# A change to a kernel

A Trainium2 kernel in raw Bass. Each change is traced through the code before it is run; then its result is given, and at the end why.

## The inputs

From the reference program:

~~~python
kernel_name = 'mk_perceiver_d1_seqx_r2_65d88d'
~~~

The reference program's inputs, by name, type and shape:

~~~text
x: float32 [1, 512, 512]
ctx_1024: float32 [1, 8192, 512]
L0_xattn_Wq: float32 [512, 1024]
L0_xattn_bq: float32 [1024]
L0_xattn_Wk: float32 [512, 1024]
L0_xattn_bk: float32 [1024]
L0_xattn_Wv: float32 [512, 1024]
L0_xattn_bv: float32 [1024]
L0_xattn_Wo: float32 [1024, 512]
L0_xattn_bo: float32 [512]
L0_attn_norm1_w: float32 [512]
L0_attn_norm2_w: float32 [512]
L0_attn_in_proj_w: float32 [2048, 512]
L0_attn_conv_w: float32 [1024, 1, 4]
L0_attn_conv_b: float32 [1024]
L0_attn_x_proj_w: float32 [64, 1024]
L0_attn_dt_proj_w: float32 [1024, 32]
L0_attn_dt_proj_b: float32 [1024]
L0_attn_A_log: float32 [1024, 16]
L0_attn_D: float32 [1024]
L0_attn_out_proj_w: float32 [512, 1024]
L0_attn_w1: float32 [2048, 512]
L0_attn_w3: float32 [2048, 512]
L0_attn_w2: float32 [512, 2048]
L0_ffn_router_w: float32 [16, 512]
L0_ffn_gate_up_w: float32 [16, 512, 1024]
L0_ffn_down_w: float32 [16, 512, 512]
L0_ffn_shared_gate_w: float32 [1024, 512]
L0_ffn_shared_up_w: float32 [1024, 512]
L0_ffn_shared_down_w: float32 [512, 1024]
~~~

## The kernel

This version passes the check below. Parts that the changes do not touch are left out, as marked.

~~~python
import math
import numpy as np
import concourse.bass as bass
from concourse import mybir
from contextlib import ExitStack
F32 = mybir.dt.float32
F16 = mybir.dt.float16
ALU = mybir.AluOpType
ACT = mybir.ActivationFunctionType
AX = mybir.AxisListType
P = 128
T = 512
D = 512
TT = T // P
DC = D // P
SA = 16.0
SW = 256.0
class Chain:
    def __init__(self, eng, sem):
        self.eng, self.sem, self.n = eng, sem, 0
# ... lines 21 to 25 left out
    def done(self, ins):
        self.inc(ins)
        self.wait()
# ... lines 29 to 38 left out
    def ps(self, name, shape, dt=F32):
        return self.ctx.enter_context(self.nc.psum_tensor(f"{self.prefix}_{name}", shape, dt))
    def sem(self, name):
        self.sems.append(self.nc.alloc_semaphore(f"{self.prefix}_{name}"))
        return self.sems[-1]
# ... lines 44 to 52 left out
NCK = S // CK
# ... lines 54 to 58 left out
def latent_queries(nc, keep, x, wq, bq, wk, wv, bk, ctxT, q_dram):
    with ExitStack() as ctx:
        m = Space(nc, ctx, "lq")
        N = NH * DH
# ... lines 63 to 67 left out
        wh, wl = (m.sb(n, [P, DC, N], F16) for n in ("wh", "wl"))
# ... lines 69 to 78 left out
        wh_ready, wl_ready, own_dve = m.sem("wh_ready"), m.sem("wl_ready"), m.sem("own_dve")
# ... lines 80 to 113 left out
        def _(act):
            def split(n):
                w, cols = halves[n]
# ... lines 117 to 129 left out
            for j in range(PAIRS):
# ... lines 131 to 133 left out
                nc.scalar.activation(qf[:, j % 4, :], qp[:, j % 4, :], ACT.Identity, bias=bqs[:, j:j + 1],
                                     scale=1.0 / SW).then_inc(qf_ready, 1)
# ... lines 136 to 140 left out
        def _(dve):
            own = Chain(dve, own_dve)
            def split(n):
                w, cols = halves[n]
# ... lines 145 to 172 left out
        def _(pe):
# ... lines 174 to 177 left out
            for j in range(PAIRS):
# ... lines 179 to 182 left out
                cols = slice(j * P, (j + 1) * P)
# ... lines 184 to 188 left out
SCORE = 1.0 / (SA * SA * 8)
BURSTS = (18, 36, 54, 71, 88, 105, 122, 139, 156, 173, 190)
def context_keys_values(nc, keep, ctxT, kd, vd, m_dram, mrow, m_out, wpack, wsplit):
    with ExitStack() as ctx:
# ... lines 193 to 216 left out
        first_ready, mr_ready, negm_ready, mt_ready, mrow_ready = (
            m.sem(n) for n in ("first_ready", "mr_ready", "negm_ready", "mt_ready", "mrow_ready"))
# ... lines 219 to 230 left out
        def _(sp):
# ... lines 232 to 241 left out
            def chunk(g, par, i, tiles, more):
                if more or g in (0, NCK - 3):
                    sp.wait_ge(ch_ready, g + 1)
                    sp.wait_ge(cl_ready, g + 1)
                    sp.dma_start(cf[par][:, :, :], ctx_v[:, :, bass.ds(g * CK + 2 * CK, CK)]).then_inc(c_in[par], 16)
# ... lines 247 to 268 left out
            last = NCK // 2 - 2
# ... lines 270 to 278 left out
        def _(pool):
            def chunk(g, par, uses, i, tiles):
                nxt = 1 - par
                for n in range(8):
                    after = n == 1 and (i is not None or g == 0)
# ... lines 284 to 305 left out
        def _(act):
            def chunk(g, par, uses, i, tiles):
                act.wait_ge(k_out[par], 64 * (uses + 1))
                act.wait_ge(v_out[par], 16 * (uses + 1))
                for n in range(8):
                    act.wait_ge(k_ready, PAIRS * g + n + 1)
                    act.wait_ge(kl_ready, PAIRS * g + n + 1)
                    nc.scalar.activation(kf[:, n % 4, :], kp[:, :], ACT.Identity,
                                         bias=bks[:, n:n + 1], scale=1.0 / SW).then_inc(kf_ready, 1)
                    act.wait_ge(kf_ready, PAIRS * g + n + 1 + 2)
                    nc.scalar.activation(ksh[par][:, n, :], kf[:, n % 4, :], ACT.Copy).then_inc(kh_ready, 1)
# ... lines 317 to 319 left out
                    nc.scalar.activation(vf[:, n % 4, :], vp[:, :], ACT.Copy, scale=1.0 / SW).then_inc(vf_ready, 1)
                    act.wait_ge(vf_ready, VT * g + n + 1 + 2)
                    nc.scalar.activation(
                        vs[par][:, half * 8:(half + 1) * 8, kt, 0:DH],
                        vf[:, n % 4, :].rearrange("p (h d) -> p h d", d=DH), ACT.Copy).then_inc(vh_ready, 1)
                    if n == 0 and (i is not None or g == 0):
# ... lines 326 to 329 left out
                        nc.scalar.activation(ch[nxt][:, :, :], cf[nxt][:, :, :], ACT.Copy,
                                             scale=SA).then_inc(ch_ready, 1)
                        act.wait_ge(ch_ready, g + 2)
                        nc.scalar.activation(cf[nxt][:, :, :], cf[nxt][:, :, :], ACT.Copy,
                                             scale=SA).then_inc(cs_ready, 1)
                    if n in tiles:
# ... lines 336 to 338 left out
                        nc.scalar.activation(th[e][:, :], tf[e][:, :], ACT.Copy, scale=SW).then_inc(th_ready, 1)
                        act.wait_ge(th_ready, i * TW + e + 1)
                        nc.scalar.activation(tf[e][:, :], tf[e][:, :], ACT.Copy, scale=SW).then_inc(ts_ready, 1)
            chunks(act, chunk)
            act.wait_ge(mt_ready, 1)
            nc.scalar.activation(mrow[:, :], kp[0:NH * TT, 0:P], ACT.Copy).then_inc(mrow_ready, 1)
# ... lines 345 to 347 left out
        def _(dve):
# ... lines 349 to 369 left out
            def chunk(g, par, uses, i, tiles):
                for n in range(8):
                    for burst, at in enumerate(BURSTS):
                        if 24 * n < at <= 24 * n + 24:
                            maxima(g, tiles_of(burst))
                            if isinstance(g, int) and g == NCK - 1 and burst == 5:
                                dve.wait_ge(s1_max, g * PAIRS * TT + 2)
                                nc.vector.reduce_max(mr[:, :], mx[:, 0:g * NH * TT].rearrange("p (c n) -> p n c", c=g),
                                                     AX.X).then_inc(first_ready, 1)
# ... lines 379 to 381 left out
            dve.wait_ge(first_ready, 1)
# ... lines 383 to 388 left out
        def _(pe):
# ... lines 390 to 405 left out
            def chunk(g, par, uses, i, tiles):
                def units(at, bank, pairs, done):
                    for k in range(12):
                        if at + k + 1 in BURSTS:
                            scores_free(g, tiles_of(BURSTS.index(at + k + 1)))
                        last = product(nc, bank, pairs[k:k + 1], start=(k == 0), stop=(k == 11))
                        if k == 11:
                            last.then_inc(done, 1)
# ... lines 414 to 417 left out
                for n in range(8):
                    pe.wait_ge(kf_ready, PAIRS * g + n + 2)
                    cols = slice(n * P, (n + 1) * P)
# ... lines 421 to 424 left out
                    tok, cols = slice(kt * P, (kt + 1) * P), slice(half * 512, (half + 1) * 512)
# ... lines 426 to 435 left out
RING = 8
# ... lines 437 to 443 left out
NST = 3
# ... lines 445 to 448 left out
def attention(nc, keep, x, q_dram, m_dram, m_out, kd, vd, sums, r_dram, bv, bo, n1w, wsplit, xs_dram):
    with ExitStack() as ctx:
# ... lines 451 to 480 left out
        own_dve, consts, vec_in, small_in = m.sem("own_dve"), m.sem("consts"), m.sem("vec_in"), m.sem("small_in")
# ... lines 482 to 487 left out
        QK = S // NQ
# ... lines 489 to 495 left out
        def _(sp):
            def load_keys(n, q):
                cols = slice(q * QK, (q + 1) * QK)
                for k, s, at in ((k_cur, 0, 0), (k_cur, 1, DH), (k_one, 0, 0)):
                    sp.dma_start(k[at:at + DH, cols],
                                 kd[s].rearrange("d h n -> d (h n)")[:, bass.ds(n * S + q * QK, QK)]).then_inc(k_in[q], 16)
            def load_values(n, q):
                sp.dma_start(vs[:, q * 2 * QP:(q + 1) * 2 * QP, :].rearrange("p k c -> p (k c)"),
                             vd.rearrange("h p s -> p h s")[:, bass.ds(n, 1), q * QK:(q + 1) * QK]
# ... lines 505 to 514 left out
            sp.dma_start(bob, bo.partition_broadcast(P)).then_inc(small_in, 16)
# ... lines 516 to 524 left out
            def store(j, e):
                h = 2 * j + e
                sp.wait_ge(acc_read, 2 * h + 4)
                sp.dma_start(sums[:, bass.ds(h * T, T)],
# ... lines 529 to 531 left out
            def factors(j):
                sp.wait_ge(o_out, j * 96 + 144)
                sp.dma_start(dn, sums.rearrange("n (j p c) -> j p n c", p=P, c=8)[bass.ds(j, 1)]
                             .rearrange("o p n c -> p (o n) c")).then_inc(dn_in, 16)
                sp.wait_ge(r_ready, j + 1)
                sp.dma_start(r_dram.rearrange("(j p c) -> j p c", p=P, c=8)[bass.ds(j, 1)]
                             .rearrange("o p c -> p (o c)"), dn[:, 0, :]).then_inc(r_out, 16)
                sp.wait_ge(r_out, j * 16 + 16)
                for e in range(2):
                    sp.dma_start(rb[e * DH:(e + 1) * DH, :],
                                 r_dram[bass.ds(j * (2 * T) + e * T, T)].partition_broadcast(DH)).then_inc(rb_in, 16)
# ... lines 543 to 554 left out
            sp.dma_start(xs, x.rearrange("(t p) d -> p t d", p=P)).then_inc(small_in, 16)
# ... lines 556 to 560 left out
        def _(pool):
            own = Chain(pool, const_ready)
            own.done(nc.gpsimd.memset(ones[:, :], 1.0))
            for first, end in zip(CONST_PAIRS, CONST_PAIRS[1:] + (HP,)):
                cols = slice(first * 2 * P, end * 2 * P)
                own.done(nc.gpsimd.memset(k_one[DH:P, cols], 0.0))
                own.done(nc.gpsimd.memset(k_one[DH:DH + 1, cols], ONE_K))
# ... lines 568 to 601 left out
        def _(act):
            def hi(h, s):
# ... lines 604 to 606 left out
                nc.scalar.activation(ph[:, s % RING, :, :], pf[:, s % FULL, :, :], ACT.Copy).then_inc(ph_ready, 1)
            def pair(h, s):
# ... lines 609 to 611 left out
                nc.scalar.activation(pf[:, s % FULL, :, :], st[:, s % HP % NST, :, :], ACT.Exp,
                                     scale=SCORE).then_inc(pf_ready, 1)
                if s and (s - 1) % 8 not in DVE_HI:
                    hi(h, s - 1)
            def high(j):
                act.wait_ge(s_ready, j + 1)
                nc.scalar.activation(oh[:, bass.ds(j, 1), :].rearrange("p o t -> p (o t)"), a0, ACT.Identity,
                                     bias=bvs[:, bass.ds(j, 1)]).then_inc(oh_ready, 1)
# ... lines 620 to 627 left out
            for c in range(DC):
                act.wait_ge(hT_ready, c + 1)
                nc.scalar.activation(keep.hh[:, c, :], hT[c], ACT.Copy, scale=nws[:, c:c + 1]).then_inc(hh_ready, 1)
        @block.vector
        def _(dve):
            own = Chain(dve, own_dve)
# ... lines 634 to 660 left out
            def reciprocals(j):
                dve.wait_ge(dn_in, j * 16 + 16)
                for e in range(1, 4):
                    nc.vector.tensor_tensor(dn[:, 0, :], dn[:, 0, :], dn[:, e, :], ALU.add).then_inc(own_dve, 1)
                    dve.wait_ge(own_dve, j * 4 + e)
                nc.vector.reciprocal(dn[:, 0, :], dn[:, 0, :]).then_inc(r_ready, 1)
                nc.vector.tensor_tensor(a0, a0, a1, ALU.add).then_inc(own_dve, 1)
            def scale(j):
                dve.wait_ge(rb_in, j * 32 + 32)
                dve.wait_ge(own_dve, j * 4 + 4)
                nc.vector.tensor_tensor(a0, a0, rb, ALU.mult).then_inc(s_ready, 1)
            def low(j):
                dve.wait_ge(oh_ready, j + 1)
                nc.vector.scalar_tensor_tensor(ol[:, bass.ds(j, 1), :].rearrange("p o t -> p (o t)"), a0,
                                               bvs[:, bass.ds(j, 1)], oh[:, bass.ds(j, 1), :].rearrange("p o t -> p (o t)"),
                                               ALU.add, ALU.subtract).then_inc(ol_ready, 1)
            pair_turns(dve, pair, end, {SUMS_AT: reciprocals, SCALE_AT: scale, LOW_AT: low}, scaled)
            reciprocals(PAIRS - 1)
            scale(PAIRS - 1)
            low(PAIRS - 1)
            own.n = 4 * PAIRS
            dve.wait_ge(small_in, 32)
# ... lines 683 to 685 left out
            for t in range(TT):
                dve.wait_ge(y_ready, t + 1)
                own.done(nc.vector.scalar_tensor_tensor(keep.x1[:, t, :], yp[t], UNSCALE, xs[:, t, :],
# ... lines 689 to 709 left out
            for c in range(DC):
                dve.wait_ge(hh_ready, c + 1)
                nc.vector.scalar_tensor_tensor(keep.hl[:, c, :], hT[c], nws[:, c:c + 1], keep.hh[:, c, :],
                                               ALU.mult, ALU.subtract).then_inc(hl_ready, 1)
        @block.tensor
        def _(pe):
            def values(h, d):
# ... lines 717 to 726 left out
                for s in step:
                    for e in range(2):
                        for c in range(2):
                            to = slice(e * DH + c * 32, e * DH + (c + 1) * 32)
# ... lines 731 to 733 left out
                for s in step:
                    if s == 0:
                        pe.wait_ge(acc_read, h * 2 + 2)
                    for n, (p, half) in enumerate((p, half) for p in (ph, pl) for half in range(2)):
                        last = nc.tensor.matmul(acc[n * 32:(n + 1) * 32, 1, :], ones[:, :], p[:, s % RING, half, :],
                                                start=(s == 0), stop=(s == HP - 1), tile_position=(0, n * 32))
                    last.then_inc(pv_done, 1)
            def scores(h, ahead, w):
# ... lines 742 to 751 left out
                elif not isinstance(g, int) or g >= NST:
                    pe.wait_ge(pf_ready, g - NST + 1)
                q = bass.ds((h + ahead) * T, T)
                for e in range(2):
                    tile = slice((2 * w + e) * P, (2 * w + e + 1) * P)
                    nc.tensor.matmul(st[:, w % NST, e, :], k_cur[:, tile], qh[:, q], start=True, stop=False)
                    last = nc.tensor.matmul(st[:, w % NST, e, :], k_one[:, tile], ql[:, q], start=False, stop=True)
                last.then_inc(st_ready, 1)
# ... lines 760 to 771 left out
            for j in range(PAIRS):
                pe.wait_ge(ol_ready, j + 1)
                for t in range(TT):
                    tok = slice(t * P, (t + 1) * P)
                    last = product(nc, yp[t], three(oh[:, j, tok], ol[:, j, tok], woh[:, j, :], wol[:, j, :]),
                                   start=(j == 0), stop=(j == PAIRS - 1))
                    if j == PAIRS - 1:
                        last.then_inc(y_ready, 1)
# ... lines 780 to 782 left out
            for c in range(DC):
                for t in range(TT):
                    last = nc.tensor.transpose(hT[c][:, t * P:(t + 1) * P], h_rows[:, t, c * P:(c + 1) * P], ident[:, :])
                last.then_inc(hT_ready, 1)
# ... lines 787 to 798 left out
UNSCALE = 1.0 / (SA * SW)
# ... lines 800 to 805 left out
def row_factor(nc, dve, own, src, st, mv, var, sd, rs, tmp, var_ready, sd_ready, n, eps, rms, rows_in=None):
# ... lines 807 to 828 left out
def transpose_rows(nc, src, dst, ident, ready):
    for c in range(DC):
        for t in range(TT):
            last = nc.tensor.transpose(dst[:, c, t * P:(t + 1) * P], src[:, t, c * P:(c + 1) * P], ident[:, :])
        last.then_inc(ready, 1)
def product(nc, out, pairs, start=True, stop=True):
    for n, (a, b) in enumerate(pairs):
        last = nc.tensor.matmul(out, a, b, start=(start and n == 0), stop=(stop and n == len(pairs) - 1))
    return last
def three(ah, al, bh, bl):
    return [(ah, bh), (ah, bl), (al, bh)]
DI = 1024
DIC = DI // P
DS = 16
# ... lines 843 to 848 stand in the diff
            .rearrange("p (n t) -> p n t", t=T) for q in range(PASSES)]
def mamba_inputs(nc, keep, convw, convb, dtb, a_log, dskip, xd_dram, wsplit):
    with ExitStack() as ctx:
        m = Space(nc, ctx, "mi")
        wh, wl = (keep.big[i].rearrange("p (c n) -> p c n", c=DC) for i in (2, 3))
        sh, sl = (m.sb(n, [P, WC], F16) for n in ("sh", "sl"))
        xp = m.sb("xp", [P, DIC, T + 3])
        cw, cb, db = m.sb("cw", [P, DIC, 4]), m.sb("cb", [P, DIC]), m.sb("db", [P, DIC])
        xih, xil = keep.yh, keep.yl
        xd = m.sb("xd", [2 * DS + DR, T])
        dtw = m.sb("dtw", [3 * DR, DI], F16)
        ds = m.sb("ds", [3 * DR, T], F16)
# ... lines 861 to 871 stand in the diff
        d_ready, pre_ready, abs_ready, exp_ready, ln_ready = (
            m.sem(n) for n in ("d_ready", "pre_ready", "abs_ready", "exp_ready", "ln_ready"))
# ... lines 874 to 887 stand in the diff
                sp.dma_start(dtw[n * DR:(n + 1) * DR, :], wsplit[s][0:DR, W.SMALL[0], at:at + DI]).then_inc(dtw_in, 16)
            sp.dma_start(al[:, :, :], a_log).then_inc(al_in, 16)
            sp.dma_start(keep.dk[:, :], dskip).then_inc(al_in, 16)
            sp.wait_ge(xd_read, 1)
            sp.dma_start(xd_dram, xd[DR:DR + 2 * DS, :]).then_inc(xd_out, 16)
            sp.wait_ge(xd_out, 16)
            for q, dst in enumerate(scan_rows(keep, 0)):
                sp.dma_start(dst, xd_dram[q * HN:(q + 1) * HN, :].partition_broadcast(P)).then_inc(next_in, 16)
            sp.wait_ge(next_in, 16 * PASSES)
        @block.gpsimd
        def _(pool):
            nc.gpsimd.memset(xp[:, :, 0:3], 0.0).then_inc(pad, 1)
            nc.gpsimd.memset(keep.zero[:, :], 0.0)
# ... lines 901 to 930 stand in the diff
                nc.scalar.activation(soft[:, c, :], pre[:, c, :], ACT.Abs).then_inc(abs_ready, 1)
            for half in halves:
                act.wait_ge(abs_ready, half.stop)
                nc.scalar.activation(soft[:, half, :], soft[:, half, :], ACT.Exp, scale=-1.0).then_inc(exp_ready, 1)
            for part in parts:
                act.wait_ge(exp_ready, 1 + part.start // (DIC // 2))
# ... lines 937 to 942 stand in the diff
            def low(c):
# ... lines 944 to 955 stand in the diff
                        own.done(ins)
                ins.then_inc(conv_ready, 1)
                if f:
                    low(f - 1)
            low(DIC - 1)
            dve.wait_ge(dh_ready, 1)
            nc.vector.scalar_tensor_tensor(ds[2 * DR:3 * DR, :], xd[0:DR, :], SA, ds[0:DR, :], ALU.mult,
# ... lines 963 to 970 stand in the diff
                nc.vector.scalar_tensor_tensor(pre[:, half, :], pre[:, half, :], 0.0, soft[:, half, :],
                                               ALU.max, ALU.add).then_inc(delta_ready, 1)
            dve.wait_ge(delta_ready, 1)
            nc.vector.tensor_tensor(keep.u[:, :], pre[:, 0, :], keep.xin[:, 0, :], ALU.mult)
            dve.wait_ge(a_ready, 1)
            nc.vector.tensor_scalar(keep.aneg[:, :, :], keep.aneg[:, :, :], -1.0, None, ALU.mult)
        @block.tensor
# ... lines 978 to 1007 stand in the diff
        bb, cc = (scan_rows(keep, first) for first in (0, 2))
        aneg, dk, u, ident, zero = keep.aneg, keep.dk, keep.u, keep.ident, keep.zero
        RB, RC, RS = 3, 3, 2
        b = [m.sb(f"b{i}", [P, HN, T]) for i in range(RB)]
        hc = [m.sb(f"hc{i}", [P, HN, T]) for i in range(RC)]
        xk = m.sb("xk", [P, 2, T])
        y = m.sb("y", [P, 2, T])
        hs = m.ps("hs", [P, RS, HN, T])
        yp = m.ps("yp", [P, T])
        op = m.ps("op", [P, TT - 1, D])
# ... lines 1018 to 1024 stand in the diff
        c_in = [m.sem(f"c_in{q}") for q in range(PASSES)]
        w_in = m.sem("w_in")
        y_ready, yh_ready, yl_ready = (m.sem(n) for n in ("y_ready", "yh_ready", "yl_ready"))
        block = ctx.enter_context(nc.Block())
        passes = [(f, q) for f in range(DIC) for q in range(PASSES)]
# ... lines 1030 to 1043 left out
        def _(sp):
            for q in range(PASSES):
                sp.dma_start(cc[q], xd_dram[DS + q * HN:DS + (q + 1) * HN, :].partition_broadcast(P)).then_inc(c_in[q], 16)
# ... lines 1047 to 1049 left out
        def _(pool):
# ... lines 1051 to 1058 left out
                nc.gpsimd.tensor_tensor(keep.yl[:, f, :], y[:, f % 2, :], keep.yh[:, f, :],
                                        ALU.subtract).then_inc(yl_ready, 1)
            for i, (f, q) in enumerate(passes):
                if q == 0 and f:
                    pool.wait_ge(b_ready, i - 1)
                    nc.gpsimd.tensor_tensor(u[:, :], keep.delta[:, f, :], keep.xin[:, f, :], ALU.mult).then_inc(u_ready, 1)
# ... lines 1065 to 1070 stand in the diff
                if i >= RB - 1 and (i - RB + 1) % PASSES in POOL_OUT:
                    output(i - RB + 1)
                if q == 5 and f:
                    low(f - 1)
            for i in range(NP - RB + 1, NP):
                if i % PASSES in POOL_OUT:
# ... lines 1077 to 1079 left out
        def _(act):
            def high(f):
                act.wait_ge(y_ready, f + 1)
                nc.scalar.activation(keep.yh[:, f, :], y[:, f % 2, :], ACT.Copy).then_inc(yh_ready, 1)
            for i, (f, q) in enumerate(passes):
                if i >= RS:
                    wait_states(act, i - RS)
                nc.scalar.activation(hs[:, i % RS, :, 0], zero[:, :], ACT.Copy)
                for n in range(HN):
                    s = q * HN + n
                    last = nc.scalar.activation(hs[:, i % RS, n, 1:], keep.delta[:, f, 1:], ACT.Exp,
                                                scale=aneg[:, f, s:s + 1])
                last.then_inc(da_ready, 1)
                if q == 0:
                    if f >= 2:
                        act.wait_ge(summed, PASSES * (f - 2) + 1)
                    nc.scalar.activation(xk[:, f % 2, :], keep.xin[:, f, :], ACT.Copy,
# ... lines 1097 to 1107 stand in the diff
                                               ALU.mult).then_inc(y_ready, 1)
            for i, (f, q) in enumerate(passes):
                h = hs[:, i % RS, :, :]
                flat = h.rearrange("p n t -> p (n t)")
                if i:
                    dve.wait_ge(b_ready, i)
                else:
                    nc.vector.tensor_tensor(b[0][:, :, :], u[:, :].unsqueeze(1).to_broadcast([P, HN, T]),
                                            bb[0], ALU.mult).then_inc(first_ready, 1)
                    dve.wait_ge(first_ready, 1)
# ... lines 1118 to 1129 left out
                if q == 0 and f:
                    gate(f - 1)
            gate(DIC - 1)
            for t in range(TT):
                dve.wait_ge(o_ready, t + 1)
                nc.vector.scalar_tensor_tensor(keep.a[:, t, :], tiles[t], UNSCALE, keep.a[:, t, :],
                                               ALU.mult, ALU.add)
        @block.tensor
        def _(pe):
            def out_proj(j, ts):
                pe.wait_ge(yl_ready, j + 1)
                for t in ts:
                    tok = slice(t * P, (t + 1) * P)
                    last = product(nc, tiles[t], three(keep.yh[:, j, tok], keep.yl[:, j, tok], wh[:, j, :], wl[:, j, :]),
                                   start=(j == 0), stop=(j == DIC - 1))
                    if j == DIC - 1:
                        last.then_inc(o_ready, 1)
            for i, (f, q) in enumerate(passes):
# ... lines 1148 to 1153 left out
                for n in range(HN):
                    last = nc.tensor.matmul(yp[:, :], ident[:, :], hc[i % RC][:, n, :],
                                            start=False, stop=(q == PASSES - 1 and n == HN - 1))
                last.then_inc(summed, 1)
# ... lines 1158 to 1166 left out
def load_gates(eng, keep, wsplit, cols, sem):
    for n, at in enumerate((W.W1[0], W.W3[0])):
        for s in range(2):
            eng.dma_start(keep.big[2 * n + s].rearrange("p (c n) -> p c n", c=DC)[:, :, cols],
                          wsplit[s][:, at:at + DC, cols]).then_inc(sem, 16)
def second_norm(nc, keep, n2w, wsplit):
    with ExitStack() as ctx:
# ... lines 1174 to 1177 left out
        hT = m.ps("hT", [P, DC, T])
        next_in, n_in, own_dve, made = (m.sem(n) for n in ("next_in", "n_in", "own_dve", "made"))
# ... lines 1180 to 1184 left out
        def _(sp):
            sp.dma_start(nw[:, :], n2w).then_inc(n_in, 16)
            load_gates(sp, keep, wsplit, slice(0, DF // 2), next_in)
# ... lines 1188 to 1192 left out
        def _(act):
# ... lines 1194 to 1196 left out
            for c in range(DC):
                act.wait_ge(hT_ready, c + 1)
                nc.scalar.activation(keep.hh[:, c, :], hT[:, c, :], ACT.Copy, scale=nws[:, c:c + 1]).then_inc(hh_ready, 1)
        @block.vector
        def _(dve):
            own = Chain(dve, own_dve)
# ... lines 1203 to 1209 left out
            for c in range(DC):
                dve.wait_ge(hh_ready, c + 1)
                nc.vector.scalar_tensor_tensor(keep.hl[:, c, :], hT[:, c, :], nws[:, c:c + 1], keep.hh[:, c, :],
# ... lines 1213 to 1219 left out
EH = 512
EHC = EH // P
# ... lines 1222 to 1228 left out
def gated_mlp(nc, keep, wsplit, gate_up, down):
    with ExitStack() as ctx:
# ... lines 1231 to 1237 left out
        parts = (slice(0, TT - 1), slice(TT - 1, TT))
        gp, up = m.ps("gp", [P, 2, T]), m.ps("up", [P, 2, T])
        op = m.ps("op", [P, TT, D])
        w_in, w2_in, own_dve = m.sem("w_in"), m.sem("w2_in"), m.sem("own_dve")
# ... lines 1242 to 1247 left out
        def _(sp):
            load_gates(sp, keep, wsplit, slice(DF // 2, DF), w_in)
# ... lines 1250 to 1255 left out
        def _(act):
            for f in range(DFC):
# ... lines 1258 to 1260 left out
                nc.scalar.activation(sg[:, f % 2, :], gp[:, f % 2, :], ACT.Silu, scale=UNSCALE).then_inc(sg_ready, 1)
                if f:
                    act.wait_ge(mf_ready, f)
                    nc.scalar.activation(mh[:, f - 1, :], mf[:, (f - 1) % 2, :], ACT.Copy).then_inc(mh_ready, 1)
            act.wait_ge(mf_ready, DFC)
            nc.scalar.activation(mh[:, DFC - 1, :], mf[:, (DFC - 1) % 2, :], ACT.Copy).then_inc(mh_ready, 1)
            act.wait_ge(next_in, 32)
            nc.scalar.activation(ex.gh[0], ex.gf[0], ACT.Copy, scale=SW).then_inc(next_h, 1)
# ... lines 1269 to 1272 left out
        def _(dve):
            own = Chain(dve, own_dve)
# ... lines 1275 to 1277 left out
            for f in range(DFC):
# ... lines 1279 to 1283 left out
                nc.vector.scalar_tensor_tensor(mf[:, f % 2, :], up[:, f % 2, :], SA * UNSCALE, sg[:, f % 2, :],
# ... lines 1285 to 1293 left out
            for n, ts in enumerate(parts):
                for t in range(ts.start, ts.stop):
                    dve.wait_ge(o_ready, t + 1)
                    own.done(nc.vector.scalar_tensor_tensor(keep.x1[:, t, :], op[:, t, :], UNSCALE, keep.x1[:, t, :],
# ... lines 1298 to 1308 left out
        def _(pe):
            for f in range(DFC):
                cols = slice(f * P, (f + 1) * P)
# ... lines 1312 to 1315 left out
                product(nc, gp[:, f % 2, :], [p for c in range(DC) for p in
                                              three(w1h[:, c, cols], w1l[:, c, cols], keep.hh[:, c, :], keep.hl[:, c, :])]
# ... lines 1318 to 1320 left out
                product(nc, up[:, f % 2, :], [p for c in range(DC) for p in
                                              three(w3h[:, c, cols], w3l[:, c, cols], keep.hh[:, c, :], keep.hl[:, c, :])]
                        ).then_inc(u_ready, 1)
            pe.wait_ge(w2_in, 32)
            for t in range(TT):
                tok = slice(t * P, (t + 1) * P)
                for j in range(DFC):
                    if t == 0:
                        pe.wait_ge(ml_ready, j + 1)
                    last = product(nc, op[:, t, :], three(mh[:, j, tok], ml[:, j, tok], w2h[:, j, :], w2l[:, j, :]),
                                   start=(j == 0), stop=(j == DFC - 1))
                last.then_inc(o_ready, 1)
# ... lines 1333 to 1335 left out
def experts(nc, keep, xs_dram, ys_dram, wsplit, gate_up, down, out):
    with ExitStack() as ctx:
# ... lines 1338 to 1345 left out
        ident16, before, ones = (m.sb(n, [P, P], F16) for n in ("ident16", "before", "ones"))
# ... lines 1347 to 1355 left out
        number, done, whose = m.sb("number", [P, OVER]), m.sb("done", [P, OVER, NE]), m.sb("whose", [P, OVER])
# ... lines 1357 to 1366 left out
        gp, up = m.ps("gp", [P, 2, T]), m.ps("up", [P, 2, T])
        op = m.ps("op", [P, TT, D])
# ... lines 1369 to 1381 left out
        own_dve = m.sem("own_dve")
# ... lines 1383 to 1393 left out
        def own_slot(e):
            return slice(e * P, (e + 1) * P)
# ... lines 1396 to 1398 left out
        def _(sp):
# ... lines 1400 to 1410 left out
            def load_gates_up(w):
# ... lines 1412 to 1416 left out
                sp.dma_start(gf[w % 3], gates_of[:, bass.ds(e, 1), :, :].rearrange("p o c n -> p (o c) n")
                             ).then_inc(g_in[w % 3], 16)
            def load_down(w):
# ... lines 1420 to 1422 left out
                sp.dma_start(df[w % 3], downs_of[:, bass.ds(e, 1), :, :].rearrange("p o c n -> p (o c) n")
# ... lines 1424 to 1486 left out
        def _(act):
            def split_down(w, p):
                cs = slice(2 * p, 2 * p + 2)
                nc.scalar.activation(dh[w % 2][:, cs, :], df[w % 3][:, cs, :], ACT.Copy, scale=SW).then_inc(dh_ready, 1)
            def split_gates(w, cs):
# ... lines 1492 to 1494 left out
                for c in cs:
                    nc.scalar.activation(gh[par][:, c, :], gf[w % 3][:, c, :], ACT.Copy, scale=SW).then_inc(gh_ready, 1)
            def down_in(w):
                act.wait_ge(d_in[w % 3], 16 * arrivals(w))
            def high(h, j):
                act.wait_ge(mf_ready, h * EHC + j + 1 + 2)
                nc.scalar.activation(mh[:, j, :], mf[:, j, :], ACT.Copy).then_inc(mh_ready, 1)
            def shared(h):
                for j in range(EHC):
                    act.wait_ge(g_ready, h * EHC + j + 1)
                    nc.scalar.activation(sg[:, j, :], gp[:, j % 2, :], ACT.Silu, scale=UNSCALE).then_inc(sg_ready, 1)
# ... lines 1506 to 1517 left out
            def rows(s):
                act.wait_ge(sx_ready, s + 1)
                nc.scalar.activation(xt[s % 2][:, :, :], sxt, ACT.Copy).then_inc(xt_ready, 1)
            def high_slot(s):
                act.wait_ge(smt_ready, s + 1)
                nc.scalar.activation(smh[:, :, :], smt, ACT.Copy).then_inc(smh_ready, 1)
            def result(s):
# ... lines 1525 to 1527 left out
                nc.scalar.activation(yc[s % 2][:, :], op[:, s % TT, :], ACT.Copy, scale=UNSCALE).then_inc(yc_ready, 1)
            def slot(s):
                w = s + 1
                act.wait_ge(sg_done, s + 1)
                nc.scalar.activation(ssg[:, :], sgp, ACT.Silu, scale=UNSCALE).then_inc(ssg_ready, 1)
# ... lines 1533 to 1545 left out
            for c in range(DC):
                act.wait_ge(hT_ready, c + 1)
                nc.scalar.activation(keep.hh[:, c, :], op[:, c, :], ACT.Copy, scale=SA).then_inc(hh_ready, 1)
            nc.scalar.activation(ah[:, :, 0, :], keep.a[:, :, :], ACT.Copy, scale=SA).then_inc(ah_ready, 1)
# ... lines 1550 to 1559 left out
        def _(dve):
# ... lines 1561 to 1565 left out
            def split_down(w, p):
                cs, par = slice(2 * p, 2 * p + 2), w % 2
# ... lines 1568 to 1593 left out
            def choose():
                dve.wait_ge(l_ready, TT)
                nc.vector.tensor_scalar(lg[:, :, :], lp, UNSCALE, None, ALU.mult).then_inc(lg_ready, 1)
# ... lines 1597 to 1698 left out
        def _(pe):
            def positions():
                pe.wait_ge(mask_ready, 1)
                for t in range(TT):
                    last = product(nc, pos[:, t, :], [(before[:, :], mask[:, t, :])] +
                                   [(ones[:, :], mask[:, k, :]) for k in range(t)])
                last.then_inc(pos_ready, 1)
                product(nc, count, [(ones[:, :], mask[:, k, :]) for k in range(TT)]).then_inc(pos_ready, 1)
            def down_shared(h):
                w = h * (SETS - 1)
                pe.wait_ge(dl_ready, w * 2 + 2)
                for t in range(TT):
# ... lines 1711 to 1715 left out
                    for j in range(EHC):
                        if t == 0:
                            pe.wait_ge(ml_ready, h * EHC + j + 1)
                        last = product(nc, op[:, t, :], three(mh[:, j, tok], ml[:, j, tok],
                                                              dh[w % 2][:, j, :], dl[w % 2][:, j, :]),
                                       start=(j == 0), stop=(j == EHC - 1))
                    last.then_inc(o_ready, 1)
            def shared(h):
                w = h * (SETS - 1)
                pe.wait_ge(gl_ready, w * DC + DC)
                for j in range(EHC):
                    for half, bank, free, ready in ((0, gp, sg_ready, g_ready), (1, up, mf_ready, u_ready)):
                        cols = slice(half * EH + j * P, half * EH + (j + 1) * P)
# ... lines 1729 to 1751 left out
            def rows(s):
# ... lines 1753 to 1757 left out
                for c in range(2 * DC):
                    last = nc.tensor.transpose(sxt[:, c, :], xr[s % 2][:, c * P:(c + 1) * P], ident16[:, :])
                last.then_inc(sx_ready, 1)
            def project(s, half, bank):
                w, x = s + 1, xt[s % 2]
                cols = slice(half * EH, (half + 1) * EH)
                for c in range(DC):
                    if half == 0:
                        pe.wait_ge(gl_ready, w * DC + c + 1)
                    last = product(nc, bank, three(x[:, c, :], x[:, DC + c, :], gh[w % 2][:, c, cols],
                                                   gl[w % 2][:, c, cols]), start=(c == 0), stop=(c == DC - 1))
                return last
            def turn(s):
# ... lines 1771 to 1775 left out
                for j in range(EHC):
                    last = nc.tensor.transpose(smt[:, j, :], smf[:, j * P:(j + 1) * P], ident[:, :])
                last.then_inc(smt_ready, 1)
            def down_slot(s):
# ... lines 1780 to 1786 left out
                last = product(nc, op[:, s % TT, :], [p for j in range(EHC) for p in
# ... lines 1788 to 1842 left out
        keep = Keep()
        keep.wkh, keep.wkl, keep.wvh, keep.wvl = (m.sb(n, [P, DC, NH * DH], F16) for n in ("wkh", "wkl", "wvh", "wvl"))
        keep.qh = m.sb("qh", [P, PAIRS, T], F16)
        keep.cf = [m.sb(f"cf{i}", [P, DC, CK]) for i in range(2)]
        keep.ch, keep.cl = ([m.sb(f"{n}{i}", [P, DC, CK], F16) for i in range(2)] for n in ("ch", "cl"))
        keep.bkc, keep.bks = m.sb("bkc", [P, PAIRS]), m.sb("bks", [P, PAIRS])
        keep.q_out = whole.sem("q_out")
# ... lines 1850 to 1853 left out
        keep = Keep()
        keep.big = [m.sb(f"big{i}", [P, 4 * WC], F16) for i in range(4)]
        keep.x1, keep.a = m.sb("x1", [P, TT, D]), m.sb("a", [P, TT, D])
        keep.hidden = m.sb("hidden", [P, 2 * DC, T], F16)
        keep.hh, keep.hl = keep.hidden[:, 0:DC, :], keep.hidden[:, DC:2 * DC, :]
        keep.ident = m.sb("ident", [P, P])
# ... lines 1860 to 1877 left out
def layout(inputs):
# ... lines 1879 to 1884 left out
    dtw = np.concatenate([b("dt_proj_w").T, np.zeros((P - DR, DI), np.float32)])
# ... lines 1886 to 1897 left out
        convw=b("conv_w").reshape(DIC, P, 4).transpose(1, 0, 2), convb=columns(b("conv_b")),
        dtb=columns(b("dt_proj_b")), a_log=b("A_log").reshape(DIC, P, DS).transpose(1, 0, 2), dskip=columns(b("D")),
# ... lines 1900 to 1912 left out
~~~

## The check

Each version is built for the chip and then run in the instruction-level simulator with its race detector on. The run must end, and the outputs must be finite and agree with the reference within bounds. A version can fail by a data race, a semaphore race, a deadlock, NaN or inf, wrong values, a read of memory that it has not written, or a refusal by the build. The simulator fills memory that was never written with NaN and refuses most reads of bytes that still belong to an earlier tile. The race detector takes semaphore waits and drains, with what follows from them, as order. Queue order serves between TensorE's matmuls and transposes, except in the row-tile case below; on another engine it does not order a compute instruction's write after an earlier compute instruction's read, whatever the distance. It also counts as data races, when nothing orders them, two engines on one PSUM bank and 32-partition quadrant, reads included; two matmuls from different row tiles of one tiling mode into one bank and quadrant; and two Pool instructions in which different Q7 cores both read or both write the same 16 partitions, the cores being counted from each operand's start partition. A wait on an engine's compute instruction covers its earlier compute instructions. Most reads of SBUF or PSUM bytes last written under another tensor's name are refused, padding included.

## Change 1, to the kernel above

~~~diff
--- before.py
+++ after.py
@@ -843,6 +843,7 @@
 DR = 32
 HN = 2
 PASSES = DS // HN
+NOW_Z = 2
 POOL_OUT = (1, 4)
 def scan_rows(keep, first):
     return [keep.big[first + q // 4][:, q % 4 * WC:(q % 4 + 1) * WC].bitcast(F32)
@@ -861,11 +862,14 @@
         pre, soft = keep.delta, m.sb("soft", [P, DIC, T])
         al = m.sb("al", [P, DIC, DS])
         zp = m.ps("zp", [P, 4, T])
-        xdp = m.ps("xdp", [2 * DS + DR, T])
-        dp = m.ps("dp", [P, 2, T])
+        xdp_bank = m.ps("xdp", [P, T])
+        xdp = xdp_bank[0:2 * DS + DR, :]
+        dp_own = m.ps("dp", [P, 3, T])
+        dp = [dp_own[:, c, :] for c in range(3)] + [xdp_bank[:, :]]
         dtw_in, next_in = m.sem("dtw_in"), m.sem("next_in")
         al_in, a_ready, delta_ready = (m.sem(n) for n in ("al_in", "a_ready", "delta_ready"))
-        small_in, pad, own_dve = m.sem("small_in"), m.sem("pad"), m.sem("own_dve")
+        conv_in, small_in, pad, own_dve = m.sem("conv_in"), m.sem("small_in"), m.sem("pad"), m.sem("own_dve")
+        tap_ready = m.sem("tap_ready")
         p_ready, p_read = m.sem("p_ready"), m.sem("p_read")
         conv_ready, xin_ready, xih_ready, xil_ready = (m.sem(n) for n in ("conv_ready", "xin_ready", "xih_ready", "xil_ready"))
         xd_ready, xd_read, xd_out, dh_ready, dl_ready = (m.sem(n) for n in ("xd_ready", "xd_read", "xd_out", "dh_ready", "dl_ready"))
@@ -874,14 +878,13 @@
         halves = (slice(0, DIC // 2), slice(DIC // 2, DIC))
         parts = [slice(c, c + 2) for c in range(0, DIC, 2)]
         block = ctx.enter_context(nc.Block())
-        LAST = 2 * DIC - 1
-        x_after = {DIC + 1: (0,), DIC + 2: (1, 2), DIC + 3: (3,), DIC + 4: (4, 5), DIC + 5: (6, 7)}
+        DVE_Z, ACT_Z = range(DIC + NOW_Z, DIC + 5), range(DIC + 5, 2 * DIC)
         xpw = [s[:, 0:DIC * 64].rearrange("p (c n) -> p c n", c=DIC) for s in (sh, sl)]
         @block.sync
         def _(sp):
-            sp.dma_start(cw[:, :, :], convw).then_inc(small_in, 16)
-            sp.dma_start(cb[:, :], convb).then_inc(small_in, 16)
-            sp.dma_start(db[:, :], dtb).then_inc(small_in, 16)
+            sp.dma_start(cw[:, :, :], convw).then_inc(conv_in, 16)
+            sp.dma_start(cb[:, :], convb).then_inc(conv_in, 16)
+            sp.dma_start(db[:, :], dtb).then_inc(conv_in, 16)
             load_split(sp, wsplit, W.SMALL, sh[:, :], sl[:, :], small_in)
             for n, s in enumerate((0, 1, 0)):
                 at = DIC * 64 + 64
@@ -901,30 +904,30 @@
         @block.scalar
         def _(act):
             def conv_out(c):
-                if c == 0:
-                    act.wait_ge(small_in, 80)
                 act.wait_ge(conv_ready, c + 1)
                 nc.scalar.activation(keep.xin[:, c, :], soft[:, c, :], ACT.Silu, bias=cb[:, c:c + 1]).then_inc(xin_ready, 1)
                 act.wait_ge(xin_ready, c + 1)
                 nc.scalar.activation(xih[:, c, :], keep.xin[:, c, :], ACT.Copy, scale=SA).then_inc(xih_ready, 1)
-            def take(f):
+            def gate(f, func):
                 act.wait_ge(p_ready, f + 1)
-                if f < DIC:
-                    nc.scalar.activation(xp[:, f, 3:], zp[:, f % 4, :], ACT.Copy, scale=UNSCALE).then_inc(p_read, 1)
-                else:
-                    nc.scalar.activation(keep.zs[:, f - DIC, :], zp[:, f % 4, :], ACT.Silu,
-                                         scale=UNSCALE).then_inc(p_read, 1)
-            after = {c + 1 + c // 2: c for c in range(DIC)}
-            for f in range(LAST):
-                take(f)
-                if f in after:
-                    conv_out(after[f])
+                nc.scalar.activation(keep.zs[:, f - DIC, :], zp[:, f % 4, :], func, scale=UNSCALE).then_inc(p_read, 1)
+            act.wait_ge(conv_in, 48)
+            act.wait_ge(pad, 1)
+            for f in range(DIC):
+                act.wait_ge(p_ready, f + 1)
+                nc.scalar.activation(xp[:, f, 3:], zp[:, f % 4, :], ACT.Copy, scale=UNSCALE).then_inc(p_read, 1)
+                act.wait_ge(p_read, f + 1)
+                nc.scalar.activation(soft[:, f, :], xp[:, f, 0:T], ACT.Copy, scale=cw[:, f, 0:1]).then_inc(tap_ready, 1)
+                if f:
+                    conv_out(f - 1)
+            conv_out(DIC - 1)
+            gate(DIC, ACT.Silu)
             act.wait_ge(xd_ready, 1)
-            nc.scalar.activation(xd[:, :], xdp[:, :], ACT.Copy, scale=UNSCALE).then_inc(xd_read, 1)
+            nc.scalar.activation(xd[:, :], xdp, ACT.Copy, scale=UNSCALE).then_inc(xd_read, 1)
             act.wait_ge(xd_read, 1)
             for n in range(2):
                 nc.scalar.activation(ds[n * DR:(n + 1) * DR, :], xd[0:DR, :], ACT.Copy, scale=SA).then_inc(dh_ready, 1)
-            take(LAST)
+            gate(DIC + 1, ACT.Silu)
             act.wait_ge(xin_ready, DIC)
             for c in range(DIC):
                 act.wait_ge(pre_ready, c + 1)
@@ -937,6 +940,8 @@
                 nc.scalar.activation(soft[:, part, :], soft[:, part, :], ACT.Ln, bias=1.0).then_inc(ln_ready, 1)
             act.wait_ge(al_in, 32)
             nc.scalar.activation(keep.aneg[:, :, :], al[:, :, :], ACT.Exp).then_inc(a_ready, 1)
+            for f in ACT_Z:
+                gate(f, ACT.Copy)
         @block.vector
         def _(dve):
             own = Chain(dve, own_dve)
@@ -944,12 +949,12 @@
                 dve.wait_ge(xih_ready, c + 1)
                 nc.vector.scalar_tensor_tensor(xil[:, c, :], keep.xin[:, c, :], SA, xih[:, c, :], ALU.mult,
                                                ALU.subtract).then_inc(xil_ready, 1)
-            dve.wait_ge(small_in, 80)
+            dve.wait_ge(conv_in, 48)
             dve.wait_ge(pad, 1)
             for f in range(DIC):
                 dve.wait_ge(p_read, f + 1)
+                dve.wait_ge(tap_ready, f + 1)
                 c = soft[:, f, :]
-                own.done(nc.vector.tensor_scalar(c, xp[:, f, 0:T], cw[:, f, 0:1], None, ALU.mult))
                 for k in range(1, 4):
                     ins = nc.vector.scalar_tensor_tensor(c, xp[:, f, k:k + T], cw[:, f, k:k + 1], c, ALU.mult, ALU.add)
                     if k < 3:
@@ -963,8 +968,13 @@
                                            ALU.subtract).then_inc(dl_ready, 1)
             for f in range(DIC):
                 dve.wait_ge(d_ready, f + 1)
-                nc.vector.tensor_scalar(pre[:, f, :], dp[:, f % 2, :], UNSCALE, db[:, f:f + 1],
+                nc.vector.tensor_scalar(pre[:, f, :], dp[f % 4], UNSCALE, db[:, f:f + 1],
                                         ALU.mult, ALU.add).then_inc(pre_ready, 1)
+            dve.wait_ge(p_read, DIC + NOW_Z)
+            for f in DVE_Z:
+                dve.wait_ge(p_ready, f + 1)
+                nc.vector.tensor_scalar(keep.zs[:, f - DIC, :], zp[:, f % 4, :], UNSCALE, None,
+                                        ALU.mult).then_inc(p_read, 1)
             dve.wait_ge(pre_ready, DIC)
             for n, half in enumerate(parts):
                 dve.wait_ge(ln_ready, n + 1)
@@ -978,30 +988,42 @@
         def _(pe):
             def x_proj(c):
                 pe.wait_ge(xil_ready, c + 1)
-                last = product(nc, xdp[:, :], three(xpw[0][:, c, :], xpw[1][:, c, :], xih[:, c, :], xil[:, c, :]),
+                last = product(nc, xdp, three(xpw[0][:, c, :], xpw[1][:, c, :], xih[:, c, :], xil[:, c, :]),
                                start=(c == 0), stop=(c == DIC - 1))
                 if c == DIC - 1:
                     last.then_inc(xd_ready, 1)
-            for f in range(2 * DIC):
-                if f >= 4:
+            def project(f, some=slice(0, 3 * DC)):
+                if f >= 4 and some.start == 0:
                     pe.wait_ge(p_read, f - 3)
                 cols = slice(f * P, (f + 1) * P)
-                product(nc, zp[:, f % 4, :], [p for c in range(DC) for p in
-                                              three(wh[:, c, cols], wl[:, c, cols], keep.hh[:, c, :], keep.hl[:, c, :])]
-                        ).then_inc(p_ready, 1)
-                if DIC < f < LAST - 1:
-                    if f == DIC + 1:
-                        pe.wait_ge(small_in, 80)
-                    for c in x_after[f]:
-                        x_proj(c)
+                last = product(nc, zp[:, f % 4, :], [p for c in range(DC) for p in
+                                                     three(wh[:, c, cols], wl[:, c, cols], keep.hh[:, c, :],
+                                                           keep.hl[:, c, :])][some],
+                               start=(some.start == 0), stop=(some.stop == 3 * DC))
+                if some.stop == 3 * DC:
+                    last.then_inc(p_ready, 1)
+            def delta(cs):
+                for c in cs:
+                    if c >= 4:
+                        pe.wait_ge(pre_ready, c - 3)
+                    nc.tensor.matmul(dp[c % 4], dtw[:, c * P:(c + 1) * P], ds[:, :], start=True,
+                                     stop=True).then_inc(d_ready, 1)
+            for f in range(DIC + 1):
+                project(f)
+            pe.wait_ge(small_in, 32)
+            for c in range(DIC):
+                x_proj(c)
+            project(DIC + 1)
             pe.wait_ge(dtw_in, 48)
             pe.wait_ge(dh_ready, 2)
             pe.wait_ge(dl_ready, 1)
-            for c in range(DIC):
-                if c >= 2:
-                    pe.wait_ge(pre_ready, c - 1)
-                nc.tensor.matmul(dp[:, c % 2, :], dtw[:, c * P:(c + 1) * P], ds[:, :], start=True,
-                                 stop=True).then_inc(d_ready, 1)
+            delta(range(0, 4))
+            project(DIC + 2, slice(0, 6))
+            delta(range(4, 6))
+            project(DIC + 2, slice(6, 12))
+            delta(range(6, 8))
+            for f in range(DIC + 3, 2 * DIC):
+                project(f)
 def mamba_scan(nc, keep, xd_dram, wsplit):
     with ExitStack() as ctx:
         m = Space(nc, ctx, "ms")
@@ -1018,7 +1040,7 @@
         tiles = [op[:, t, :] for t in range(TT - 1)] + [hs[:, 0, 0, :]]
         o_ready = m.sem("o_ready")
         wh, wl = keep.hidden, keep.outl
-        first_ready = m.sem("first_ready")
+        first_ready, zs_ready = m.sem("first_ready"), m.sem("zs_ready")
         da_ready, scanned, summed = (m.sem(n) for n in ("da_ready", "scanned", "summed"))
         dve_hc, pool_hc = m.sem("dve_hc"), m.sem("pool_hc")
         u_ready, b_ready, xk_ready = m.sem("u_ready"), m.sem("b_ready"), m.sem("xk_ready")
@@ -1065,6 +1087,8 @@
                     pool.wait_ge(u_ready, f)
                 if i >= RB:
                     pool.wait_ge(scanned, i - RB + 1)
+                if i == 1:
+                    pool.wait_ge(first_ready, 1)
                 if i:
                     nc.gpsimd.tensor_tensor(b[i % RB][:, :, :], u[:, :].unsqueeze(1).to_broadcast([P, HN, T]),
                                             bb[q], ALU.mult).then_inc(b_ready, 1)
@@ -1097,11 +1121,15 @@
                                          scale=dk[:, f:f + 1]).then_inc(xk_ready, 1)
                 if q == 2 and f:
                     high(f - 1)
+                if i == 3:
+                    nc.scalar.activation(keep.zs[:, NOW_Z:, :], keep.zs[:, NOW_Z:, :], ACT.Silu).then_inc(zs_ready, 1)
             high(DIC - 1)
         @block.vector
         def _(dve):
             def gate(f):
                 dve.wait_ge(summed, PASSES * (f + 1))
+                if f >= NOW_Z:
+                    dve.wait_ge(zs_ready, 1)
                 if f >= 2:
                     dve.wait_ge(yl_ready, f - 1)
                 nc.vector.scalar_tensor_tensor(y[:, f % 2, :], yp[:, :], SA, keep.zs[:, f, :], ALU.mult,
~~~

### Trace

1. Hunks in order.
 - Constants: `NOW_Z = 2`.
 - Allocation: `xdp_bank` becomes [P, T] with `xdp` its first 64 partitions; `dp_own` has 3 banks, and `dp` lists four banks, the fourth being `xdp_bank`. New semaphores `conv_in` and `tap_ready`.
 - SP: cw, cb and db now count on `conv_in`.
 - ACT: the first conv tap moves here; z gates 8 and 9 stay Silu; `ACT_Z` = 13..15 comes after `aneg`.
 - DVE: tap 0 removed; `dp[f % 4]`; `DVE_Z` = 10..12 copied out, incrementing `p_read`.
 - PE: `project` can be split; deltas are interleaved with it.
 - Scan: `zs_ready`, a Pool wait on `first_ready`, an in-place Silu of `keep.zs[:, 2:, :]` at i == 3, and a wait in DVE's `gate`.

2. Space. PSUM in `mamba_inputs` is zp 4 + xdp 1 + dp 3 = 8 banks of 2 KiB, exactly the eight that the Trainium skill's PSUM page gives per partition. No new SBUF tensor appears. It fits.

3. DMA counts. cw, cb and db give 3 × 16 = 48, and ACT and DVE both wait `conv_in` 48. `small_in` keeps the high and low halves from `load_split`: the old total of 80 less 48 is 32, which is PE's `pe.wait_ge(small_in, 32)`. Both waits are for full totals.

4. Conv tap on ACT. Does the tap read an unfinished xp? The copy increments `p_read`, then `act.wait_ge(p_read, f + 1)` precedes the tap, and `act.wait_ge(pad, 1)` covers columns 0..2. In this phase only ACT increments `p_read`. DVE waits `p_read` f+1 and `tap_ready` f+1 before reading and rewriting `soft[:, f, :]`. Taps 1 and 2 still end in `own.done(ins)`; the chain counts itself, so losing one `done` per f changes no constant. The removed wait on `small_in` for cb is replaced by `conv_in` 48 at the head of ACT.

5. Could the conv phase deadlock? At f=0 ACT copies and taps. At f=1 it copies, taps, then `conv_out(0)` waits `conv_ready` 1, which DVE gives from tap 0. DVE at f=1 needs `tap_ready` 2, issued by ACT before `conv_out(0)`, then `low(0)` needs `xih_ready` 1. At f=7 and in the tails, `conv_out(7)` waits `conv_ready` 8 and `low(7)` waits `xih_ready` 8. PE's project(4) waits `p_read` 1 and project(8) waits 5. No cycle.

6. The shared bank. The matmul into `dp[3]` = `xdp_bank` comes in `delta(range(0, 4))`, after `pe.wait_ge(dh_ready, 2)`. ACT increments `dh_ready` after the xd copy and its `xd_read` wait, so the only reader of xdp has finished. Deltas 4..7 wait `pre_ready` 1..4, the DVE reads of the same banks. DVE's read of `dp[3]` stays under the same tensor.

7. Split project(10). `slice(0, 6)` has start True at its first matmul and stop False; `slice(6, 12)` has start False and stop True at 12 = 3·DC, with one `p_ready` increment. The deltas in between go to other banks, so their start clears nothing in zp[2]. The accumulation is intact.

8. `p_read` in the z phase. ACT gives 1..8 from the x copies, then gate(8) and gate(9) give 9 and 10. DVE has `dve.wait_ge(p_read, DIC + NOW_Z)`, that is 10, so its three increments for f=10, 11, 12 follow all of ACT's first ten. Are the later ACT increments likewise ordered after DVE's three?
 - ACT gate(13) waits only `p_ready` 14 and then increments `p_read`.
 - `p_ready` 14 is PE's project(13), whose wait is `p_read` f−3 = 10, already met by ACT's gate(9).
 - PE's other waits before it are `pre_ready` up to 4, `dh_ready`, `dl_ready` and `dtw_in`. All of these come before DVE's z copies.

9. Does anything else on ACT hold gate(13) behind DVE's copies? Between gate(9) and `ACT_Z` the waits are `xin_ready`, `pre_ready` up to 8, `abs_ready`, `exp_ready` and `al_in` 32. The last DVE instruction thus covered is `pre_ready` 8, issued just before the z copies. A wait covers an engine's earlier instructions, not later ones. ACT never waits on `delta_ready`, which is the first DVE signal after the copies.

10. Consequence, with numbers. Take `p_read` = 10, with DVE stalled before f=10.
 - PE finishes projects 10, 11, 12 and 13: their waits are 7, 8, 9 and 10.
 - ACT finishes Abs, Exp, Ln and `aneg`, sees `p_ready` 14, reads zp[1] and raises `p_read` to 11.
 - PE's project(14) waits `p_read` 11, meant to say that DVE read f=10 out of zp[2]. ACT's f=13 increment can meet it instead, and PE would overwrite zp[2] unread.
 - In the same way the wait of 12 for project(15), on zp[3], can be met by a mix of ACT and DVE increments.
 So the waits can be met by unordered increments of two engines. In ordinary timing DVE's copies come well before ACT's Abs/Exp/Ln chain ends, so values would be right. The order is still not established by any printed line.

11. Remaining deadlock check. DVE's z copies need `p_ready` 11..13, which PE reaches without them; project(14) needs DVE's f=10. No cycle.

12. Scan. `keep.zs[:, 2:, :]` is read and written by one ACT instruction with matching shapes. DVE's `gate(f)` for f ≥ 2 waits `zs_ready` 1, and f = 0, 1 were already Silu'd. Pool's `first_ready` wait at i == 1 is met by DVE's first product, which does not depend on Pool's b[1]. How the block boundary orders the previous writes of zs rests on lines left out.

13. Ranking. The build and the conv phase hold. The fault is on `p_read`: increments from DVE (f = 10..12) and ACT (f = 13) are unordered, while PE waits for 11 and 12. This surfaces as a semaphore race; the possible overwrite of zp[2] is its consequence and would be a data race only through the same hole. The forecast is a semaphore race.

Verdict before the run: it fails with a semaphore race (chance of passing: 7 in 100).

### Result

The version failed with a semaphore race.

~~~text
SemaphoreRace: Activation (I-6593) increments semaphore 113:mi_p_read from 13 to 14 and is not ordered after PE (I-6941)'s wait for it >= 11, which can be met by DVE (I-6694) (incremented it to 11) and also by this update: on hardware the wait may pass after either.
~~~

## Trying a fix

Steps 8 to 10 found this. In the message, Activation's update from 13 to 14 is `gate(13, ACT.Copy)`, DVE's update to 11 is the f=10 copy, and PE's wait for 11 is `project(14)`. One repair is to order the `ACT_Z` increments after DVE's three.

~~~diff
--- before.py
+++ after.py
@@ -941,4 +941,5 @@
             act.wait_ge(al_in, 32)
             nc.scalar.activation(keep.aneg[:, :, :], al[:, :, :], ACT.Exp).then_inc(a_ready, 1)
+            act.wait_ge(p_read, ACT_Z.start)
             for f in ACT_Z:
                 gate(f, ACT.Copy)
~~~

`ACT_Z.start` is 13: ten increments from ACT and three from DVE. Every `ACT_Z` increment then follows those that PE's waits for 11 and 12 count. The new risk is a deadlock, but DVE's copies need only `p_ready` 13, and `project(12)` waits for `p_read` 9; DVE waits for `ln_ready` only after them. No space or total changes. A second fault in the scan's left-out lines remains possible, but the printed waits look complete. Chance of passing: 89 in 100.

The patched version passed the check.

The run confirms that one wait for 13 before `ACT_Z` satisfies the detector; nothing ran on a chip. It cures the fault with more order than the buffers need: `gate(13)` reads `zp[:, 1, :]` yet now waits for DVE's third copy. A semaphore for DVE alone, on which `project(14)` and `project(15)` waited, would mend it too. The forecast's "DVE's copies need only `p_ready` 13" is false: `dve.wait_ge(p_read, DIC + NOW_Z)` stands before them, already met by ACT's first ten.

## Why change 1 failed

The rule comes from the message: an increment that can meet a wait but was not counted by it must be ordered after the wait, or after the increments that the wait counted. Before the change `take` on ACT made all increments of `p_read`, in one sequence.

On a chip the code permits harm: if DVE lags behind ACT's Abs, Exp and Ln chain, PE overwrites `zp[:, 2, :]` unread. The engines are unsynchronized, as the Trainium skill's big-picture page says. Whether that timing would occur is not run, and it looks unlikely.

The trace in hindsight. The forecast was right, and by the true cause. Steps 9 and 10 decided it.

Step 8's list, "PE's other waits before it are `pre_ready` up to 4, `dh_ready`, `dl_ready` and `dtw_in`", is incomplete: `small_in` 32, `xil_ready` and `p_read` up to 9 also stand there; the conclusion holds.

Step 5's "which DVE gives from tap 0" is loose: tap 0 is now ACT's, and `conv_ready` stands on DVE's last tap, `k` = 3. The absence of a cycle holds.

Step 11 says "project(14) needs DVE's f=10"; by step 10 ACT's f=13 can also meet that wait.

Step 3's 32 infers the left-out `load_split`. Step 12's doubt about the block boundary rested on left-out lines; the patched version leaves the scan alone and passes.

To carry over. When a change hands part of a loop's buffer reads to a second engine but keeps one counting semaphore, check for each wait, and for both engines, that every increment it did not count is ordered after the wait or after the increments it counted; ordering the second engine's increments after the first's early ones does not cover the first's later ones.
